# Transformer block: cross-attention, retention and a quantised feed-forward layer

A Trainium2 kernel in raw Bass, and a series of changes to it. Each change is traced through the code, then its result is given.

The kernel normalises 8 tiles of 128 tokens, runs cross-attention for 32 sequences over 257 keys, then runs retention and a quantised feed-forward layer tile by tile. The sync queue loads and stores, the tensor engine multiplies and transposes into eight PSUM banks, the scalar engine copies banks out and evaluates exponentials and activations, and the vector and GPSIMD engines do the elementwise work. Each engine has its own program, and named semaphores that count finished instructions are the only order between engines. Buffers such as `probs`, `hq`, `hqT` and the banks are reused on every trip, so each rewrite needs a wait that covers the last reader. The `tail` functions pipeline the token tiles: retention for tile t runs beside the feed-forward work of tile t - 2.

## The inputs

The reference program's inputs, by name, type and shape:

~~~text
x: float32 [32, 32, 512]
ctx_1024: float32 [32, 257, 512]
mask_1x1xSxS2_ik0: int32 [1, 1, 32, 257]
L0_xattn_W_q: float32 [512, 512]
L0_xattn_b_q: float32 [512]
L0_xattn_W_k: float32 [512, 512]
L0_xattn_b_k: float32 [512]
L0_xattn_W_v: float32 [512, 512]
L0_xattn_b_v: float32 [512]
L0_xattn_W_o: float32 [512, 512]
L0_xattn_b_o: float32 [512]
L0_attn_Wq: float32 [512, 512]
L0_attn_Wk: float32 [512, 512]
L0_attn_Wv: float32 [512, 512]
L0_attn_Wg: float32 [512, 512]
L0_attn_bg: float32 [512]
L0_attn_Wo: float32 [512, 512]
L0_attn_bo: float32 [512]
L0_attn_ln_gamma: float32 [512]
L0_attn_ln_beta: float32 [512]
L0_ffn_W1: float32 [2048, 512]
L0_ffn_b1: float32 [2048]
L0_ffn_W2: float32 [512, 2048]
L0_ffn_b2: float32 [512]
~~~

## The kernel

This version passes the check below. Parts that the changes do not touch are left out, as marked.

~~~python
from contextlib import ExitStack
import numpy as np
import concourse.bass as bass
from concourse import mybir
ALU = mybir.AluOpType
ACT = mybir.ActivationFunctionType
AX_X = mybir.AxisListType.X
F32 = mybir.dt.float32
F32R = mybir.dt.float32r
BF16 = mybir.dt.bfloat16
I32 = mybir.dt.int32
RADD = bass.bass_isa.ReduceOp.add
P = 128
B, S, D = 32, 32, 512
KEYS = 257
KPAD = KEYS + 1
H, DH = 16, 32
C = D // P
HG = P // DH
T = B * S // P
SPT = P // S
FF = 2048
FC = FF // P
SCALE = float(DH) ** -0.5
MASKED = -(2.0 ** 100)
ROUND = 1.5 * 2.0 ** 23
QB = 127.0
ATT_EPS, RET_EPS, QUANT_EPS = 1e-5, 1e-3, 1e-5
BIG = 3.0e38
BASE = 16512
def build_block(nc, x, ctx_t, last_t, mask, ident, decay,
                w_xq, w_xk, w_xv, w_xo, w_q, w_k, w_v, w_g, w_o, w_1, w_2,
                b_xq, b_xk, b_xv, b_xo, b_g, b_o, gamma, beta, b_1, b_2, last_values, out):
    with ExitStack() as stack:
        def sb(name, shape, dt, offset):
            return nc.alloc_sbuf_tensor_at(name, [P] + shape, dt, offset=BASE + offset)
        def pair(name, shape, offset):
            size = 4 * int(np.prod(shape))
            return [sb(f"{name}_{p}", shape, F32R, offset + size * i) for i, p in enumerate(("high", "low"))]
        def sem(name):
            return stack.enter_context(nc.semaphore(name))
        K = 1024
        X = sb("X", [T, D], F32, 0)
# ... lines 44 to 48 left out
        def vec(name, shape):
            nonlocal small_at
            t = sb(name, shape, F32, small_at)
            small_at += -(-4 * int(np.prod(shape)) // 32) * 32
            return t
        def norm_vectors(name, n):
            return vec(name + "_stats", [n, 6]), vec(name + "_moments", [n, 2]), vec(name + "_veps", [n]), vec(name + "_rstd", [n])
# ... lines 56 to 69 left out
        U = 51 * K
        assert small_at <= U
        R = U + 80 * K
        END = 229344 - BASE
        wk, wv = pair("wk", [C, D], U), pair("wv", [C, D], U + 16 * K)
        qT = [sb(f"qT{half}", [C, 512], F32, U + (32 + 16 * half) * K) for half in range(2)]
        OT = sb("OT", [C, B * S], F32, U + 64 * K)
# ... lines 77 to 120 left out
        bank = [stack.enter_context(nc.psum_tensor(f"bank{i}", [P, 512], F32)) for i in range(8)]
        bank_b = {i: bank[i][:, :].bitcast(BF16) for i in (0, 5, 6)}
        x_landed, ident_landed, small_landed = (
            [sem(f"x{k}_landed") for k in range(T // 2)], sem("ident_landed"), sem("small_landed"))
        stage_landed = [sem("stage0_landed"), sem("stage1_landed")]
        weights_high, weights_low = sem("weights_high"), sem("weights_low")
        placed_landed = {"v": sem("v_landed"), "g": sem("g_landed")}
        placed_high, placed_low, b1_landed = sem("placed_high"), sem("placed_low"), sem("b1_landed")
        inputs_set, exponents_set, residual_biased = sem("inputs_set"), sem("exponents_set"), sem("residual_biased")
        x_stats, x_moments, x_veps, x_rstd = sem("x_stats"), sem("x_moments"), sem("x_veps"), sem("x_rstd")
        x_scaled, x_turned, xT_high, xT_low = sem("x_scaled"), sem("x_turned"), sem("xT_high"), sem("xT_low")
        last_projected, last_kept, last_stored = sem("last_projected"), sem("last_kept"), sem("last_stored")
        q_projected, q_kept = sem("q_projected"), sem("q_kept")
        context_landed, context_high, context_split = sem("context_landed"), sem("context_high"), sem("context_split")
        last_landed, queries_picked = [sem("last0_landed"), sem("last1_landed")], sem("queries_picked")
        keys_projected, keys_kept = sem("keys_projected"), sem("keys_kept")
        values_projected, values_kept = sem("values_projected"), sem("values_kept")
        scores_ready, scores_masked, exps_ready = sem("scores_ready"), sem("scores_masked"), sem("exps_ready")
        sums_inverted, mixed_summed = sem("sums_inverted"), sem("mixed_summed")
        probs_turned, probs_kept = sem("probs_turned"), sem("probs_kept")
        last_weighed, mixed, mixed_kept = sem("last_weighed"), sem("mixed"), sem("mixed_kept")
        mixed_turned, OT_kept = sem("mixed_turned"), sem("OT_kept")
        ffn_landed = [sem("ffn0_landed"), sem("ffn1_landed")]
        ffn_summed, ffn_step, ffn_scaled = sem("ffn_summed"), sem("ffn_step"), sem("ffn_scaled")
        o_high, o_low, o_projected, o_added = sem("o_high"), sem("o_low"), sem("o_projected"), sem("o_added")
# ... lines 146 to 157 left out
        y_stats, y_moments, y_veps, y_rstd = sem("y_stats"), sem("y_moments"), sem("y_veps"), sem("y_rstd")
        y_scaled, y_step, y_rounded, y_ready = sem("y_scaled"), sem("y_step"), sem("y_rounded"), sem("y_ready")
        y_turned, yT_kept = sem("y_turned"), sem("yT_kept")
        hidden, h_biased, h_active = sem("hidden"), sem("h_biased"), sem("h_active")
        h_step, h_rounded, h_ready = sem("h_step"), sem("h_rounded"), sem("h_ready")
        h_measured = sem("h_measured")
        h_turned, hT_kept = sem("h_turned"), sem("hT_kept")
        ffn_projected, ffn_biased, out_ready, stored = (
            sem("ffn_projected"), sem("ffn_biased"), sem("out_ready"), sem("stored"))
        block = stack.enter_context(nc.Block())
        def later(n):
            return not isinstance(n, int) or n >= 1
        def hold(dve, place, signal, value):
            dve.wait_ge(signal, value)
            dve.memset(carrier[:, place:place + 1], 0.0)
        def chunked(w):
            return w.rearrange("(c p) n -> p c n", p=P)
# ... lines 175 to 189 left out
        def staged_ready(eng, n):
            eng.wait_ge(stage_landed[n % 2], 16 * (n // 2 + 1))
        O_BANK = (0, 1, 7)
        QKVG_BANK = (0, 1, 3, 2)
        S_BANK = (5, 6, 3, 1)
        UP_BANK = (5, 6, 3, 4)
        @block.sync
        def _(sp):
            def load_weight(n):
                if n >= 2:
                    sp.wait_ge(weights_low, n - 1)
                    if n == 4:
                        sp.wait_ge(last_projected, 1)
                sp.dma_start(stage[n % 2][:, :, :], chunked(staged_weights[n][0])).then_inc(stage_landed[n % 2], 16)
            def load_tokens(k):
                part = slice(2 * k, 2 * k + 2)
                sp.dma_start(X[:, part, :], x.rearrange("(t p) d -> p t d", p=P)[:, part, :]).then_inc(x_landed[k], 16)
            load_tokens(0)
            load_tokens(1)
            load_weight(0)
            load_tokens(2)
            load_tokens(3)
            load_weight(1)
            load_weight(2)
            sp.wait_ge(inputs_set, 2)
            sp.dma_start(raw[:, :, 0:KEYS], ctx_t[:, :, 0, :].rearrange("c p k -> p c k")).then_inc(context_landed, 16)
            sp.wait_ge(last_kept, 2 * C - 1)
            sp.dma_start(last_values, vlast[0:B, :].rearrange("b (j w) -> b j w", j=HG)).then_inc(last_stored, 16)
            sp.wait_ge(last_stored, 16)
            def load_last(b, par):
                sp.dma_start(v_last[par][:, :, :],
                             last_values[bass.ds(b, 1), :, :].rearrange("b j w -> (b j) w").unsqueeze(1).broadcast_to(
                                 [HG, S, C * DH])).then_inc(last_landed[par], 16)
            load_last(0, 0)
            def load(b, par):
                sp.wait_ge(context_split, b)
                sp.dma_start(raw[:, :, 0:KEYS],
                             ctx_t[:, :, bass.ds(b, 1), :].rearrange("c p b k -> p c (b k)")).then_inc(context_landed, 16)
                if later(b - 1):
                    sp.wait_ge(last_weighed, b - 1)
                load_last(b, par)
            load(1, 1)
            with sp.Fori(1, B // 2) as i:
                load(2 * i, 0)
                load(2 * i + 1, 1)
            sp.wait_ge(ffn_step, 24)
            load_weight(3)
            load_weight(4)
            sp.wait_ge(queries_picked, B)
            for w, n in ((w_v, "v"), (w_g, "g")):
                sp.dma_start(placed[n][:, :, :], chunked(w)).then_inc(placed_landed[n], 16)
            load_weight(5)
            load_weight(6)
            sp.wait_ge(OT_kept, B)
            for dst, src in tail_rows:
                sp.dma_start(dst, src).then_inc(rows_landed, 16)
            sp.wait_ge(o_projected, T)
            sp.dma_start(row_b1[:, :], b_1.unsqueeze(0).broadcast_to([P, FF])).then_inc(b1_landed, 16)
            with sp.Fori(0, T) as t:
                sp.wait_ge(out_ready, t + 1)
                sp.dma_start(out[bass.ds(t * P, P), :], X[:, bass.ds(t, 1), :].rearrange("p t d -> p (t d)")).then_inc(stored, 16)
            sp.wait_ge(stored, 16 * T)
        @block.tensor
        def _(pe):
            def turn_x(t):
                pe.wait_ge(x_scaled, t + 1)
                if t >= 2:
                    pe.wait_ge(xT_low, t - 1)
# ... lines 258 to 277 left out
            project_queries(3)
            pe.wait_ge(small_landed, 16 * len(small))
            project_queries(4)
            project_queries(5)
# ... lines 282 to 299 left out
            def project_values(b, par, half):
                pe.wait_ge(keys_kept, 4 * b + 2 + half)
                product(pe, bank[1 + half][:, :], lambda i, c: ctxs[par][i][:, c, half * P:(half + 1) * P],
                        lambda j, c: wv[j][:, c, :]).then_inc(values_projected, 1)
            def score_inputs(b):
                pe.wait_ge(queries_picked, b + 1)
                pe.wait_ge(keys_kept, 4 * b + 4)
            def score(b, par):
                for g in range(C):
                    for r in range(HG):
                        rows, place = slice(DH * r, DH * (r + 1)), (r + g) % HG
                        last = pe.matmul(bank[4 + g][S * place:S * (place + 1), 0:KEYS], qs[par][rows, g, :],
                                         kT[rows, g, :], start=True, stop=True)
                    last.then_inc(scores_ready, 1)
            def turn(b):
                pe.wait_ge(exps_ready, 4 * b + 4)
                for half in range(2):
                    for g in range(C):
                        last = pe.transpose(bank[4 + half][:, g * P:(g + 1) * P],
                                            probs[:, g, half * P:(half + 1) * P], idf[:, :])
                    last.then_inc(probs_turned, 1)
            def mix(b, par):
# ... lines 322 to 333 left out
            def turn_mixed(b):
                pe.wait_ge(mixed_kept, b + 1)
                pe.transpose(bank[3][:, P:2 * P], o_sb[:, :, :].rearrange("p g w -> p (g w)"), idf[:, :]).then_inc(mixed_turned, 1)
            def sequence(b, par):
                project_keys(b, par)
                if later(b - 1):
                    turn_mixed(b - 2)
                project_values(b, par, 0)
                if later(b):
                    turn(b - 1)
                project_values(b, par, 1)
                score_inputs(b)
                if later(b):
                    mix(b - 1, 1 - par)
                score(b, par)
# ... lines 349 to 378 left out
            def project_tokens(t, n, ffn=True):
                if isinstance(t, int) and t == 0:
                    pe.wait_ge(*((weights_low, 5), (weights_low, 6), (placed_low, 1), (placed_low, 2))[n])
                    if n < 2:
                        pe.wait_ge(o_added, T - 1 + n)
                if n == 0:
                    pe.wait_ge(tT_low, t + 1)
                    if ffn:
                        pe.wait_ge(yT_kept, t - 1)
                if n == 1 and later(t):
                    pe.wait_ge(s_decayed, 4 * t)
                if n == 2 and ffn:
                    pe.wait_ge(h_biased, 4 * (t - 2) + 3)
                if n == 3 and later(t):
                    pe.wait_ge(gT_low, t)
                product(pe, bank[QKVG_BANK[n]][:, :], lambda i, c: tT[i][:, c, :],
                        lambda j, c: wt["qkvg"[n]][j][:, c, :]).then_inc(t_projected, 1)
            def turn_queries_keys(t):
                for n, source in enumerate((q_sb, k_sb)):
                    pe.wait_ge(qkv_kept, 3 * t + 1 + n)
                    for c in range(C):
                        last = pe.transpose(bank[n][:, c * P:(c + 1) * P], source[:, c * P:(c + 1) * P], idf[:, :])
                    last.then_inc(qk_turned, 1)
            def retention_scores(t, down, more):
                pe.wait_ge(tqT_kept, t + 1)
                pe.wait_ge(tkT_kept, t + 1)
                pe.wait_ge(qkv_kept, 3 * t + 3)
                if down and more:
                    pe.wait_ge(hT_kept, 2 * (t - 2) + 2)
                for g in range(C):
                    for j in range(HG):
                        rows = slice(DH * j, DH * (j + 1))
                        last = pe.matmul(bank[S_BANK[j]][:, g * P:(g + 1) * P], tkT[rows, g, :], tqT[rows, g, :],
                                         start=True, stop=True)
                        if g == C - 1:
                            last.then_inc(s_ready, 1)
# ... lines 415 to 431 left out
            def turn_gated(t):
                pe.wait_ge(r_gated, t + 1)
                for c in range(C):
                    last = pe.transpose(bank[2][:, c * P:(c + 1) * P], r_sb[:, c * P:(c + 1) * P], idf[:, :])
                last.then_inc(g_turned, 1)
            def project_gated(t, to, ffn=True):
                pe.wait_ge(gT_low, t + 1)
                if isinstance(t, int) and t == 0:
                    pe.wait_ge(weights_low, 7)
                if ffn:
                    pe.wait_ge(h_biased, 4 * t)
                product(pe, bank[to][:, :], lambda i, c: gT[i][:, c, :],
                        lambda j, c: wt["o"][j][:, c, :]).then_inc(r_projected, 1)
            def turn_quantised(t):
                pe.wait_ge(y_ready, t + 1)
                for c in range(C):
                    last = pe.transpose(bank_b[0][:, c * P:(c + 1) * P], yq[:, c * P:(c + 1) * P], idb[:, :])
                last.then_inc(y_turned, 1)
            def feed_up(t, quarters):
                pe.wait_ge(yT_kept, t + 1)
                for n in quarters:
# ... lines 453 to 455 left out
                    last.then_inc(hidden, 1)
            def turn_hidden(t):
                for half in range(2):
                    pe.wait_ge(h_ready, 2 * t + 1 + half)
                    for c in range(FC // 2):
                        f = half * FC // 2 + c
                        last = pe.transpose(bank_b[5 + half][:, c * P:(c + 1) * P], hq[:, f * P:(f + 1) * P], idb[:, :])
                    last.then_inc(h_turned, 1)
            def feed_down(t, chunks=range(FC), to=7):
                for f in chunks:
                    if f % (FC // 2) == 0:
                        pe.wait_ge(hT_kept, 2 * t + 1 + f // (FC // 2))
                    last = pe.matmul(bank[to][:, :], hqT[:, f, :], w2q[:, f, :], start=(f == 0), stop=(f == FC - 1))
                if chunks[-1] == FC - 1:
                    last.then_inc(ffn_projected, 1)
            def tail(t, back=True, down=True, more=True):
                project_tokens(t, 0, down)
                project_tokens(t, 1, down)
                if back:
                    turn_gated(t - 1)
                project_tokens(t, 2, down)
                if back:
                    project_gated(t - 1, 4, down)
                turn_queries_keys(t)
                if down and more:
                    turn_hidden(t - 2)
                project_tokens(t, 3, down)
                retention_scores(t, down, more)
                if down and more:
                    feed_down(t - 2)
                if more:
                    turn_tokens(t + 1)
# ... lines 488 to 522 left out
        def _(act):
            act.dma_start(idf[:, :], ident).then_inc(ident_landed, 16)
            for dst, src in small:
                act.dma_start(dst, src).then_inc(small_landed, 16)
            def split_weight(n):
                staged_ready(act, n)
                act.activation(staged_weights[n][1][0][:, :, :], stage[n % 2][:, :, :], ACT.Copy).then_inc(weights_high, 1)
            def x_high(t):
                act.wait_ge(x_turned, t + 1)
                act.activation(xT[t // C][0][:, :, t % C * P:(t % C + 1) * P], bank[t % 2][:, :].rearrange("p (c n) -> p c n", c=C),
                               ACT.Copy).then_inc(xT_high, 1)
            def keep_queries(n):
                half, g = n // C, n % C
                act.wait_ge(q_projected, n + 1)
                act.activation(qT[half][:, g, :], bank[4 + n % 4][:, :], ACT.Identity,
                               bias=bxq[:, g:g + 1]).then_inc(q_kept, 1)
            for t in range(C):
                x_high(t)
                if t == 1:
                    split_weight(0)
            act.wait_ge(small_landed, 16 * len(small))
            for k in range(2):
                keep_queries(k)
# ... lines 546 to 554 left out
            for g in range(C):
                to = vlast[0:B, :].rearrange("b (j g w) -> b g j w", j=HG, g=C)[:, g, :, :]
                of = bank[3][0:B, :].rearrange("b (g j w) -> b g j w", g=C, j=HG)[:, g, :, :]
                act.activation(to[:, g:HG, :], of[:, 0:HG - g, :], ACT.Copy).then_inc(last_kept, 1)
                if g:
                    act.activation(to[:, 0:g, :], of[:, HG - g:HG, :], ACT.Copy).then_inc(last_kept, 1)
            keep_queries(6)
            keep_queries(7)
            def keep_keys(b, m):
                act.wait_ge(keys_projected, 4 * b + m + 1)
                act.activation(kT[:, m, :], bank[m % 3][:, 0:KEYS], ACT.Identity,
                               bias=bxk[:, m:m + 1]).then_inc(keys_kept, 1)
            def exponentiate(b, g):
                act.wait_ge(scores_masked, 4 * b + g + 1)
                act.activation(probs[:, g, :], probs[:, g, :], ACT.Exp, bias=nmax[:, g:g + 1], scale=-1.0,
                               accum_out=rowsum[:, g:g + 1]).then_inc(exps_ready, 1)
            def keep_values(b, par, half):
                act.wait_ge(values_projected, 2 * b + half + 1)
                act.activation(vals[:, par, half, :], bank[1 + half][:, :], ACT.Copy).then_inc(values_kept, 1)
            def keep_turned(b):
                for half in range(2):
                    act.wait_ge(probs_turned, 2 * b + half + 1)
                    act.activation(pT[:, half, :, :], bank[4 + half][:, :].rearrange("p (g n) -> p g n", g=C), ACT.Copy).then_inc(probs_kept, 1)
            def sequence(b, par):
                if later(b):
                    exponentiate(b - 1, 0)
                    exponentiate(b - 1, 1)
                keep_keys(b, 0)
                if later(b):
                    exponentiate(b - 1, 2)
                    exponentiate(b - 1, 3)
                for m in range(1, C):
                    keep_keys(b, m)
                keep_values(b, par, 0)
                if later(b):
                    keep_turned(b - 1)
                keep_values(b, par, 1)
            def sum_magnitudes(n, k):
                act.wait_ge(ffn_landed[k], 8 * (n - k) + 16)
                flat = stage[k][:, :, :].rearrange("p c n -> p (c n)")
                act.activation(flat, flat, ACT.Abs,
                               accum_out=w_sums[:, :, :].rearrange("p m c -> p (m c)")[:, bass.ds(n, 1)]).then_inc(ffn_summed, 1)
# ... lines 597 to 610 left out
            def tokens_high(t):
                act.wait_ge(t_turned, t + 1)
                act.activation(tT[0][:, :, :], bank[2][:, :].rearrange("p (c n) -> p c n", c=C), ACT.Copy).then_inc(tT_high, 1)
            def output_high(k):
                part = slice(256 * k, 256 * k + 256)
                if k == T // 2 - 1:
                    act.wait_ge(OT_kept, B)
                act.activation(oT[0][:, :, part], OT[:, :, part], ACT.Copy).then_inc(o_high, 1)
            def split_placed(n):
                act.wait_ge(placed_landed[n], 16)
                act.activation(wt[n][0][:, :, :], placed[n][:, :, :], ACT.Copy).then_inc(placed_high, 1)
# ... lines 622 to 638 left out
            def keep_projected(t, n):
                act.wait_ge(t_projected, 4 * t + n + 1)
                act.activation((q_sb, k_sb, v_sb)[n][:, :], bank[QKVG_BANK[n]][:, :], ACT.Copy).then_inc(qkv_kept, 1)
            def keep_queries_keys(t):
                for n, (to, kept) in enumerate(((tqT, tqT_kept), (tkT, tkT_kept))):
                    act.wait_ge(qk_turned, 2 * t + n + 1)
                    act.activation(to[:, :, :], bank[n][:, :].rearrange("p (c n) -> p c n", c=C), ACT.Copy).then_inc(kept, 1)
            def activate_hidden(t, n):
                act.wait_ge(h_biased, 4 * t + n + 1)
                part = h_sb[:, n * 512:(n + 1) * 512]
                act.activation(part, part, ACT.Gelu).then_inc(h_active, 1)
            def gated_high(t):
                act.wait_ge(g_turned, t + 1)
                act.activation(gT[0][:, :, :], bank[2][:, :].rearrange("p (c n) -> p c n", c=C), ACT.Copy,
                               scale=0.5).then_inc(gT_high, 1)
            def keep_hidden(t, half):
                act.wait_ge(h_turned, 2 * t + half + 1)
                act.activation(hqT[:, half * FC // 2:(half + 1) * FC // 2, :],
                               bank_b[5 + half][:, :].rearrange("p (c n) -> p c n", n=P), ACT.Copy).then_inc(hT_kept, 1)
            def keep_quantised(t):
                act.wait_ge(y_turned, t + 1)
                act.activation(yqT[:, :, :], bank_b[0][:, 0:D].rearrange("p (c n) -> p c n", c=C), ACT.Copy).then_inc(yT_kept, 1)
            def tail(t, back=True, down=True, more=True):
# ... lines 662 to 664 left out
                keep_projected(t, 0)
                keep_projected(t, 1)
                if back:
                    gated_high(t - 1)
                keep_projected(t, 2)
                keep_queries_keys(t)
                if down and more:
                    keep_hidden(t - 2, 0)
                    keep_hidden(t - 2, 1)
                act.wait_ge(gates_biased, t + 1)
                act.activation(th_sb[:, :], z_sb[:, :], ACT.Tanh, scale=0.5).then_inc(tanh_ready, 1)
                if more:
                    tokens_high(t + 1)
                if back:
                    keep_quantised(t - 1)
# ... lines 680 to 703 left out
        def _(pool):
# ... lines 705 to 709 left out
            def invert_deviation(norm, eps, n, n_moments, moments, veps, rstd, t):
                _, mom, ve, rs = norm
                pool.wait_ge(moments, n_moments)
                pool.tensor_tensor(ve[:, 0:n], mom[:, 0:n, 1], eps[:, 0:n], ALU.add).then_inc(veps, 1)
                pool.wait_ge(veps, t + 1)
                pool.tensor_tensor(rs[:, 0:n], ve[:, 0:n], minus_half[:, 0:n], ALU.pow).then_inc(rstd, 1)
            for k in range(T // 2):
                part = [v[:, 2 * k:2 * k + 2] for v in x_norm]
                invert_deviation(part, eps_ln, 2, 2 * k + 2, x_moments, x_veps, x_rstd, k)
            pool.wait_ge(small_landed, 16 * len(small))
            pool.wait_ge(x_scaled, T)
            pool.tensor_tensor(X[:, :, :], X[:, :, :], row_xo[:, :].unsqueeze(1).broadcast_to([P, T, D]),
                               ALU.add).then_inc(residual_biased, 1)
            pool.wait_ge(q_kept, 2 * C)
            def pick_queries(b, par, half):
# ... lines 725 to 732 left out
            def load_chunk(n):
                to = stage[n % 2][:, :, :] if chunks[n].ndim == 3 else flat[n % 2]
                pool.dma_start(to, chunks[n]).then_inc(ffn_landed[n % 2], 16)
            def chunk_ready(n):
                pool.wait_ge(ffn_landed[n % 2], 16 * (n // 2 + 1))
            def pass_chunk(n):
                pool.wait_ge(ffn_summed, n + 1)
                load_chunk(n + 2)
# ... lines 741 to 750 left out
            def quantise_chunk(n, between):
# ... lines 752 to 754 left out
                to = w1q[:, m, :] if m < C else w2q[:, 4 * (m - C):4 * (m - C + 1), :].rearrange("p f d -> p (f d)")
                pool.tensor_scalar(at, at, w_inv[:, m // C:m // C + 1], ROUND, ALU.mult, ALU.add).then_inc(ffn_step, 1)
                pool.wait_ge(ffn_step, 3 * m + 1)
                pool.tensor_scalar(at, at, ROUND, 1.0, ALU.subtract, ALU.min).then_inc(ffn_step, 1)
                pool.wait_ge(ffn_step, 3 * m + 2)
                between()
                pool.tensor_scalar(to, at, -1.0, None, ALU.max).then_inc(ffn_step, 1)
                pool.wait_ge(ffn_step, 3 * m + 3)
                if n + 2 < 16:
# ... lines 764 to 781 left out
            def add_bias(t):
                pool.wait_ge(t_scaled, t + 1)
                at = X[:, bass.ds(t, 1), :].rearrange("p t d -> p (t d)")
                pool.tensor_tensor(at, at, row_bo[:, :], ALU.add).then_inc(t_rebiased, 1)
            def deviations(t):
                invert_deviation(t_norm, eps_ln, 1, t + 2, t_moments, t_veps, t_rstd, t + 1)
# ... lines 788 to 790 left out
            invert_deviation(t_norm, eps_ln, 1, 1, t_moments, t_veps, t_rstd, 0)
            pool.wait_ge(rows_landed, 16 * len(tail_rows))
            add_bias(0)
            invert_deviation(t_norm, eps_ln, 1, 2, t_moments, t_veps, t_rstd, 1)
# ... lines 795 to 802 left out
        def _(dve):
            def split_weight(n):
                dve.wait_ge(weights_high, n + 1)
                high, low = staged_weights[n][1]
                dve.tensor_tensor(low[:, :, :], stage[n % 2][:, :, :], high[:, :, :].bitcast(F32),
                                  ALU.subtract).then_inc(weights_low, 1)
# ... lines 809 to 815 left out
            def scale_x(t):
# ... lines 817 to 820 left out
                dve.tensor_scalar(xn[:, t % 2, :], X[:, t, :], x_norm[1][:, t, 0:1], x_norm[3][:, t:t + 1],
                                  ALU.subtract, ALU.mult).then_inc(x_scaled, 1)
            def x_low(t):
                dve.wait_ge(xT_high, t + 1)
# ... lines 825 to 847 left out
            x_low(3)
            dve.wait_ge(small_landed, 16 * len(small))
            dve.wait_ge(ident_landed, 16)
            dve.tensor_scalar(mbias_early[:, :], mask_i[:, :], 0, MASKED, ALU.is_equal, ALU.mult).then_inc(inputs_set, 1)
            dve.tensor_copy(idb[:, :], idf[:, :]).then_inc(inputs_set, 1)
            measure_x(2)
# ... lines 854 to 870 left out
            def mask_scores(b, g):
                if g == 0 and later(b):
                    hold(dve, 5, last_weighed, b)
                hold(dve, g, scores_ready, 4 * b + g + 1)
                dve.tensor_tensor_reduce(out=probs[:, g, :], in0=bank[4 + g][:, 0:KEYS], in1=mbias[:, :], scale=-SCALE,
                                         scalar=BIG, op0=ALU.add, op1=ALU.min,
                                         accum_out=nmax[:, g:g + 1]).then_inc(scores_masked, 1)
            def invert_sums(b):
                dve.wait_ge(exps_ready, 4 * b + 4)
                dve.reciprocal(rrow[:, :], rowsum[:, :]).then_inc(sums_inverted, 1)
            def weigh_last(b, par, nth):
                dve.wait_ge(last_landed[par], 16 * nth + 16)
                if later(b):
                    dve.wait_ge(mixed_kept, b)
                hold(dve, 6, exps_ready, 4 * b + 4)
                dve.tensor_tensor(last_part[:, :, :], v_last[par][:, :, :],
                                  probs[:, :, KEYS - 1:KEYS].broadcast_to([P, C, DH]), ALU.mult).then_inc(last_weighed, 1)
            def keep_mixed(b):
                dve.wait_ge(last_weighed, b + 1)
                dve.wait_ge(mixed, b + 1)
                dve.tensor_tensor(o_sb[:, :, :], last_part[:, :, :], bank[3][:, 0:P].rearrange("p (g w) -> p g w", g=C),
                                  ALU.add).then_inc(mixed_summed, 1)
                dve.wait_ge(sums_inverted, b + 1)
                dve.wait_ge(mixed_summed, b + 1)
                dve.tensor_tensor(o_sb[:, :, :], o_sb[:, :, :], rrow[:, :].unsqueeze(2).broadcast_to([P, C, DH]),
                                  ALU.mult).then_inc(mixed_kept, 1)
            def keep_output(b):
                dve.wait_ge(mixed_turned, b + 1)
                dve.tensor_tensor(OT[:, :, bass.ds(b * S, S)], bank[3][:, P:2 * P].rearrange("p (j q) -> p j q", j=HG),
                                  bxv[:, :].unsqueeze(2).broadcast_to([P, HG, S]), ALU.add).then_inc(OT_kept, 1)
            def sequence(b, par, nth, more=True):
                if later(b):
                    for g in range(C):
                        mask_scores(b - 1, g)
                if later(b):
                    invert_sums(b - 1)
                if later(b - 1):
                    keep_output(b - 2)
                if more:
                    split_context(b + 1, 1 - par)
                else:
                    split_weight(3)
                if later(b):
                    weigh_last(b - 1, 1 - par, nth + par - 1)
                    keep_mixed(b - 1)
# ... lines 916 to 922 left out
            def tile(t):
                return X[:, bass.ds(t, 1), :].rearrange("p t d -> p (t d)")
            def moments_of(source, norm, stats, moments, n, place):
                dve.bn_stats(norm[0][:, 0, :], source).then_inc(stats, 1)
                hold(dve, place, stats, n)
                dve.bn_aggr(norm[1][:, 0, :], norm[0][:, 0, :]).then_inc(moments, 1)
            def measure_tokens(t):
                moments_of(tile(t), t_norm, t_stats, t_moments, t + 1, 4)
            def scale_tokens(t):
                dve.wait_ge(t_rstd, t + 1)
                dve.tensor_scalar(tn[:, :], tile(t), t_norm[1][:, 0, 0:1], t_norm[3][:, 0:1],
                                  ALU.subtract, ALU.mult).then_inc(t_scaled, 1)
            def tokens_low(t):
                dve.wait_ge(tT_high, t + 1)
                dve.tensor_tensor(tT[1][:, :, :], bank[2][:, :].rearrange("p (c n) -> p c n", c=C),
                                  tT[0][:, :, :].bitcast(F32), ALU.subtract).then_inc(tT_low, 1)
            def output_low(k):
                dve.wait_ge(o_high, k + 1)
                part = slice(256 * k, 256 * k + 256)
                dve.tensor_tensor(oT[1][:, :, part], OT[:, :, part], oT[0][:, :, part].bitcast(F32),
                                  ALU.subtract).then_inc(o_low, 1)
# ... lines 944 to 948 left out
            def add_output(t):
                dve.wait_ge(o_projected, t + 1)
                dve.tensor_tensor(X[:, t, :], X[:, t, :], bank[O_BANK[t % 3]][:, :], ALU.add).then_inc(o_added, 1)
            dve.wait_ge(values_projected, 2 * B)
            output_low(0)
            for g in range(C):
                mask_scores(B - 1, g)
            keep_output(B - 2)
            output_low(1)
            invert_sums(B - 1)
            weigh_last(B - 1, 1, B // 2 - 1)
            output_low(2)
            add_output(0)
            add_output(1)
            keep_mixed(B - 1)
            split_weight(4)
# ... lines 965 to 981 left out
            def quantiser(scales, step, n, weight):
                dve.wait_ge(step, 4 * n + 1)
                dve.tensor_scalar(scales[:, 1:2], scales[:, 0:1], QUANT_EPS, 1.0 / QB, ALU.max, ALU.mult).then_inc(step, 1)
                dve.wait_ge(step, 4 * n + 2)
                dve.reciprocal(scales[:, 2:3], scales[:, 1:2]).then_inc(step, 1)
                dve.tensor_scalar(scales[:, 3:4], scales[:, 1:2], w_scale[:, weight:weight + 1], None, ALU.mult).then_inc(step, 1)
                dve.wait_ge(step, 4 * n + 4)
            def measure_normed(t):
                moments_of(tile(t), y_norm, y_stats, y_moments, t + 1, 5)
            def quantise_tokens(t):
                dve.wait_ge(y_rstd, t + 1)
                dve.tensor_scalar(y_sb[:, :], tile(t), y_norm[1][:, 0, 0:1], y_norm[3][:, 0:1],
                                  ALU.subtract, ALU.mult).then_inc(y_scaled, 1)
                dve.wait_ge(y_scaled, t + 1)
                dve.tensor_reduce(y_quant[:, 0:1], y_sb[:, :], AX_X, ALU.max, apply_absolute_value=True).then_inc(y_step, 1)
                quantiser(y_quant, y_step, t, 0)
                dve.tensor_scalar(y_sb[:, :], y_sb[:, :], y_quant[:, 2:3], ROUND, ALU.mult, ALU.add).then_inc(y_rounded, 1)
                dve.wait_ge(y_rounded, t + 1)
                dve.tensor_scalar(yq[:, :], y_sb[:, :], ROUND, QB, ALU.subtract, ALU.min).then_inc(y_ready, 1)
            def bias_hidden(t, n):
                part = slice(n * 512, (n + 1) * 512)
                dve.wait_ge(hidden, 4 * t + n + 1)
                dve.scalar_tensor_tensor(out=h_sb[:, part], in0=bank[UP_BANK[n]][:, :], scalar=y_quant[:, 3:4],
                                         in1=row_b1[:, part], op0=ALU.mult, op1=ALU.add).then_inc(h_biased, 1)
            def gate(t):
                dve.wait_ge(t_projected, 4 * t + 4)
                dve.tensor_tensor(z_sb[:, :], bank[QKVG_BANK[3]][:, :], row_bg[:, :], ALU.add).then_inc(gates_biased, 1)
            def finish_gate(t):
                dve.wait_ge(tanh_ready, t + 1)
                dve.scalar_tensor_tensor(out=z_sb[:, :], in0=th_sb[:, :], scalar=1.0, in1=z_sb[:, :],
                                         op0=ALU.add, op1=ALU.mult).then_inc(gates_ready, 1)
            def decay_scores(t):
                for j in range(HG):
                    dve.wait_ge(s_ready, 4 * t + j + 1)
                    dve.tensor_tensor(s_sb[:, j, :, :], bank[S_BANK[j]][:, :].rearrange("p (c n) -> p c n", c=C),
                                      dec[:, j, :, :], ALU.mult).then_inc(s_decayed, 1)
            def measure_part(t, n, parts):
                size = FF // parts
                dve.wait_ge(h_active, 4 * t + (n + 1) * 4 // parts)
                dve.tensor_reduce(h_max[:, n:n + 1], h_sb[:, n * size:(n + 1) * size], AX_X, ALU.max,
                                  apply_absolute_value=True).then_inc(h_measured, 1)
            def scale_hidden(t, parts, measured, scales):
                dve.wait_ge(h_measured, measured)
                dve.tensor_reduce(scales[:, 0:1], h_max[:, 0:parts], AX_X, ALU.max).then_inc(h_step, 1)
                quantiser(scales, h_step, t, 1)
            def quantise_hidden(t, half, scales=h_quant):
                part = slice(half * FF // 2, (half + 1) * FF // 2)
                dve.tensor_scalar(h_sb[:, part], h_sb[:, part], scales[:, 2:3], ROUND, ALU.mult, ALU.add).then_inc(h_rounded, 1)
                dve.wait_ge(h_rounded, 2 * t + half + 1)
                dve.tensor_scalar(hq[:, part], h_sb[:, part], ROUND, QB, ALU.subtract, ALU.min).then_inc(h_ready, 1)
            def scale_retained(t):
                dve.wait_ge(r_turned, t + 1)
                moments_of(bank[7][:, :], r_norm, r_stats, r_moments, t + 1, 6)
                dve.wait_ge(r_moments, t + 1)
                dve.scalar_tensor_tensor(out=r_sb[:, :], in0=bank[7][:, :], scalar=r_norm[1][:, 0, 0:1],
                                         in1=row_gamma[:, :], op0=ALU.subtract, op1=ALU.mult).then_inc(r_scaled, 1)
            def gate_retained(t):
                dve.wait_ge(r_rstd, t + 1)
                dve.wait_ge(r_scaled, t + 1)
                dve.scalar_tensor_tensor(out=r_sb[:, :], in0=r_sb[:, :], scalar=r_norm[3][:, 0:1],
                                         in1=row_beta[:, :], op0=ALU.mult, op1=ALU.add).then_inc(r_shifted, 1)
                dve.wait_ge(r_shifted, t + 1)
                dve.wait_ge(gates_ready, t + 1)
                dve.tensor_tensor(r_sb[:, :], r_sb[:, :], z_sb[:, :], ALU.mult).then_inc(r_gated, 1)
            def add_forward(t, part=h_sb[:, 0:D], scales=h_quant, place=7):
                dve.wait_ge(ffn_projected, t + 1)
                dve.scalar_tensor_tensor(out=part, in0=bank[place][:, :], scalar=scales[:, 3:4],
                                         in1=row_b2[:, :], op0=ALU.mult, op1=ALU.add).then_inc(ffn_biased, 1)
                dve.wait_ge(ffn_biased, t + 1)
                dve.tensor_tensor(tile(t), tile(t), part, ALU.add).then_inc(out_ready, 1)
                dve.wait_ge(out_ready, t + 1)
            def gated_low(t):
# ... lines 1054 to 1057 left out
            def add_retained(t, place):
                dve.wait_ge(r_projected, t + 1)
                dve.wait_ge(t_rebiased, t + 1)
                dve.tensor_tensor(tile(t), tile(t), bank[place][:, :], ALU.add).then_inc(r_added, 1)
                hold(dve, 7, r_added, t + 1)
            def tail(t, back=True, down=True, more=True):
                if back:
                    scale_retained(t - 1)
# ... lines 1066 to 1097 left out
            dve.wait_ge(o_added, T)
            dve.wait_ge(rows_landed, 16 * len(tail_rows))
            tail(0, back=False, down=False)
            dve.wait_ge(b1_landed, 16)
# ... lines 1102 to 1104 left out
            tail(T - 1, more=False)
            dve.wait_ge(h_ready, 2 * (T - 2))
            bias_hidden(T - 2, 0)
            bias_hidden(T - 2, 1)
# ... lines 1109 to 1112 left out
            measure_part(T - 2, 0, 4)
            measure_part(T - 2, 1, 4)
            gated_low(T - 1)
            measure_part(T - 2, 2, 4)
            measure_part(T - 2, 3, 4)
            scale_hidden(T - 2, 4, 2 * (T - 2) + 4, last_quant)
            dve.wait_ge(h_turned, 2 * (T - 2))
            quantise_hidden(T - 2, 0, last_quant)
            add_retained(T - 1, 1)
            measure_normed(T - 1)
            quantise_hidden(T - 2, 1, last_quant)
            quantise_tokens(T - 1)
            add_forward(T - 3, part=r_sb[:, :])
            dve.wait_ge(h_ready, 2 * (T - 1))
            for n in range(4):
                bias_hidden(T - 1, n)
# ... lines 1129 to 1147 left out
    def by_place(a):
        heads = a.reshape(C, HG, DH, -1)
        return np.stack([np.stack([heads[g, (p - g) % HG] for g in range(C)]) for p in range(HG)]).reshape(D, -1)
# ... lines 1151 to 1163 left out
def kernel(**inputs):
# ... lines 1165 to 1168 left out
    args = {n: nc.dram_tensor(f"in_{n}", a.shape, mybir.dt.from_np(a.dtype), kind="ExternalInput").ap()
            for n, a in arrays.items()}
    last_values = nc.dram_tensor("last_values", (B, HG, C * DH), F32, kind="Internal").ap()
    out = nc.dram_tensor("out", (B * S, D), F32, kind="ExternalOutput").ap()
# ... lines 1173 to 1176 left out
~~~

## The check

Each version is built for the chip and then run in the instruction-level simulator with its race detector on. The run must end, and the outputs must be finite and agree with the reference within bounds. A version can fail by a data race (a PSUM bank conflict among them), a semaphore race, a deadlock, NaN or inf, wrong values, a read of memory that it has not written, or a refusal by the build. The simulator fills memory that was never written with NaN and refuses most reads of bytes that still belong to an earlier tile.

## Change 1, to the kernel above

~~~diff
--- before.py
+++ after.py
@@ -161,7 +161,7 @@
         hidden, h_biased, h_active = sem("hidden"), sem("h_biased"), sem("h_active")
         h_step, h_rounded, h_ready = sem("h_step"), sem("h_rounded"), sem("h_ready")
         h_measured = sem("h_measured")
-        h_turned, hT_kept = sem("h_turned"), sem("hT_kept")
+        h_turned, hT_kept, hT_landed = sem("h_turned"), sem("hT_kept"), [sem("hT0_landed"), sem("hT1_landed")]
         ffn_projected, ffn_biased, out_ready, stored = (
             sem("ffn_projected"), sem("ffn_biased"), sem("out_ready"), sem("stored"))
         block = stack.enter_context(nc.Block())
@@ -193,6 +193,7 @@
         QKVG_BANK = (0, 1, 3, 2)
         S_BANK = (5, 6, 3, 1)
         UP_BANK = (5, 6, 3, 4)
+        TURNED = T - 3
         @block.sync
         def _(sp):
             def load_weight(n):
@@ -245,9 +246,22 @@
                 sp.dma_start(dst, src).then_inc(rows_landed, 16)
             sp.wait_ge(o_projected, T)
             sp.dma_start(row_b1[:, :], b_1.unsqueeze(0).broadcast_to([P, FF])).then_inc(b1_landed, 16)
-            with sp.Fori(0, T) as t:
+            def turn_hidden(t):
+                if later(t):
+                    sp.wait_ge(ffn_projected, t)
+                for half in range(2):
+                    sp.wait_ge(h_ready, 2 * t + 1 + half)
+                    sp.dma_start_transpose(hqT[:, half * FC // 2:(half + 1) * FC // 2, :],
+                                           hq[:, half * FF // 2:(half + 1) * FF // 2]).then_inc(hT_landed[half], 16)
+            def store(t):
                 sp.wait_ge(out_ready, t + 1)
                 sp.dma_start(out[bass.ds(t * P, P), :], X[:, bass.ds(t, 1), :].rearrange("p t d -> p (t d)")).then_inc(stored, 16)
+            for t in range(TURNED):
+                turn_hidden(t)
+                if t:
+                    store(t - 1)
+            with sp.Fori(TURNED - 1, T) as t:
+                store(t)
             sp.wait_ge(stored, 16 * T)
         @block.tensor
         def _(pe):
@@ -403,8 +417,6 @@
                 pe.wait_ge(tqT_kept, t + 1)
                 pe.wait_ge(tkT_kept, t + 1)
                 pe.wait_ge(qkv_kept, 3 * t + 3)
-                if down and more:
-                    pe.wait_ge(hT_kept, 2 * (t - 2) + 2)
                 for g in range(C):
                     for j in range(HG):
                         rows = slice(DH * j, DH * (j + 1))
@@ -464,7 +476,10 @@
             def feed_down(t, chunks=range(FC), to=7):
                 for f in chunks:
                     if f % (FC // 2) == 0:
-                        pe.wait_ge(hT_kept, 2 * t + 1 + f // (FC // 2))
+                        if isinstance(t, int) and t >= TURNED:
+                            pe.wait_ge(hT_kept, 2 * (t - TURNED) + 1 + f // (FC // 2))
+                        else:
+                            pe.wait_ge(hT_landed[f // (FC // 2)], 16 * t + 16)
                     last = pe.matmul(bank[to][:, :], hqT[:, f, :], w2q[:, f, :], start=(f == 0), stop=(f == FC - 1))
                 if chunks[-1] == FC - 1:
                     last.then_inc(ffn_projected, 1)
@@ -477,8 +492,6 @@
                 if back:
                     project_gated(t - 1, 4, down)
                 turn_queries_keys(t)
-                if down and more:
-                    turn_hidden(t - 2)
                 project_tokens(t, 3, down)
                 retention_scores(t, down, more)
                 if down and more:
@@ -652,7 +665,7 @@
                 act.activation(gT[0][:, :, :], bank[2][:, :].rearrange("p (c n) -> p c n", c=C), ACT.Copy,
                                scale=0.5).then_inc(gT_high, 1)
             def keep_hidden(t, half):
-                act.wait_ge(h_turned, 2 * t + half + 1)
+                act.wait_ge(h_turned, 2 * (t - TURNED) + half + 1)
                 act.activation(hqT[:, half * FC // 2:(half + 1) * FC // 2, :],
                                bank_b[5 + half][:, :].rearrange("p (c n) -> p c n", n=P), ACT.Copy).then_inc(hT_kept, 1)
             def keep_quantised(t):
@@ -668,9 +681,6 @@
                     gated_high(t - 1)
                 keep_projected(t, 2)
                 keep_queries_keys(t)
-                if down and more:
-                    keep_hidden(t - 2, 0)
-                    keep_hidden(t - 2, 1)
                 act.wait_ge(gates_biased, t + 1)
                 act.activation(th_sb[:, :], z_sb[:, :], ACT.Tanh, scale=0.5).then_inc(tanh_ready, 1)
                 if more:
@@ -1028,6 +1038,9 @@
                 part = slice(half * FF // 2, (half + 1) * FF // 2)
                 dve.tensor_scalar(h_sb[:, part], h_sb[:, part], scales[:, 2:3], ROUND, ALU.mult, ALU.add).then_inc(h_rounded, 1)
                 dve.wait_ge(h_rounded, 2 * t + half + 1)
+                if half == 0 and later(t) and not (isinstance(t, int) and t > TURNED):
+                    dve.wait_ge(hT_landed[0], 16 * t)
+                    dve.wait_ge(hT_landed[1], 16 * t)
                 dve.tensor_scalar(hq[:, part], h_sb[:, part], ROUND, QB, ALU.subtract, ALU.min).then_inc(h_ready, 1)
             def scale_retained(t):
                 dve.wait_ge(r_turned, t + 1)
@@ -1116,7 +1129,7 @@
             measure_part(T - 2, 2, 4)
             measure_part(T - 2, 3, 4)
             scale_hidden(T - 2, 4, 2 * (T - 2) + 4, last_quant)
-            dve.wait_ge(h_turned, 2 * (T - 2))
+            dve.wait_ge(h_turned, 2)
             quantise_hidden(T - 2, 0, last_quant)
             add_retained(T - 1, 1)
             measure_normed(T - 1)
~~~

For tiles before `TURNED`, the transposes of `hq` into `hqT` move from the tensor engine and scalar copies to DMA transposes on the sync queue, with waits and counts rebased. Two things are to be checked: whether `hq` and `hqT` are rewritten only after the `hT_landed` transposes and `feed_down` have finished reading them, and whether the rebased `h_turned` and `hT_kept` counts match at every wait from tile `TURNED` on.

`quantise_hidden` writes `hq`. For tiles 0 to 4 two sync-queue transposes read it, each adding 16 to its own `hT_landed`. Tile t's first write now follows waits for `16 * t` on both semaphores, so the transposes of all t earlier tiles have landed. The guard includes t = `TURNED` = 5, where it asks for 80.

`feed_down` reads `hqT` after `16 * t + 16` per half, and its last matmul raises `ffn_projected`. The sync queue waits for `ffn_projected` of t before it overwrites `hqT` with tile t. The Trainium skill's page "TensorE: Matmul & The Clock Gate" has matmuls complete in program order, so tile t - 1 has been consumed. Tile 5's scalar copies into `hqT` await `h_turned`, raised behind `feed_down(4)` on the tensor engine.

In `tail`, `feed_down(t - 2)` needs `more`, so its last tile there is 4. `h_turned` and `hT_kept` therefore start from zero at tile 5. `keep_hidden` awaits 1 and 2 of `h_turned` for that tile, and `feed_down` awaits 1 and 2 of `hT_kept`. Before tile 6 enters `hq`, `dve.wait_ge(h_turned, 2)` covers both transposes of tile 5. The wait dropped from `retention_scores` guarded bank reads that `tail` no longer makes.

Verdict: it passes the check.

Result: the version passed the check.

## Change 2, to the kernel above

~~~diff
--- before.py
+++ after.py
@@ -136,7 +136,7 @@
         keys_projected, keys_kept = sem("keys_projected"), sem("keys_kept")
         values_projected, values_kept = sem("values_projected"), sem("values_kept")
         scores_ready, scores_masked, exps_ready = sem("scores_ready"), sem("scores_masked"), sem("exps_ready")
-        sums_inverted, mixed_summed = sem("sums_inverted"), sem("mixed_summed")
+        sums_inverted, probs_ready = sem("sums_inverted"), sem("probs_ready")
         probs_turned, probs_kept = sem("probs_turned"), sem("probs_kept")
         last_weighed, mixed, mixed_kept = sem("last_weighed"), sem("mixed"), sem("mixed_kept")
         mixed_turned, OT_kept = sem("mixed_turned"), sem("OT_kept")
@@ -312,7 +312,7 @@
                                          kT[rows, g, :], start=True, stop=True)
                     last.then_inc(scores_ready, 1)
             def turn(b):
-                pe.wait_ge(exps_ready, 4 * b + 4)
+                pe.wait_ge(probs_ready, 4 * b + 4)
                 for half in range(2):
                     for g in range(C):
                         last = pe.transpose(bank[4 + half][:, g * P:(g + 1) * P],
@@ -875,35 +875,48 @@
                 dve.tensor_tensor_reduce(out=probs[:, g, :], in0=bank[4 + g][:, 0:KEYS], in1=mbias[:, :], scale=-SCALE,
                                          scalar=BIG, op0=ALU.add, op1=ALU.min,
                                          accum_out=nmax[:, g:g + 1]).then_inc(scores_masked, 1)
-            def invert_sums(b):
-                dve.wait_ge(exps_ready, 4 * b + 4)
-                dve.reciprocal(rrow[:, :], rowsum[:, :]).then_inc(sums_inverted, 1)
+            def invert_sums(b, pair_):
+                dve.wait_ge(exps_ready, 4 * b + 2 * pair_ + 2)
+                part = slice(2 * pair_, 2 * pair_ + 2)
+                dve.reciprocal(rrow[:, part], rowsum[:, part]).then_inc(sums_inverted, 1)
+            def normalise(b, g):
+                dve.wait_ge(sums_inverted, 2 * b + g // 2 + 1)
+                dve.tensor_scalar(probs[:, g, :], probs[:, g, :], rrow[:, g:g + 1], None, ALU.mult).then_inc(probs_ready, 1)
             def weigh_last(b, par, nth):
                 dve.wait_ge(last_landed[par], 16 * nth + 16)
                 if later(b):
                     dve.wait_ge(mixed_kept, b)
-                hold(dve, 6, exps_ready, 4 * b + 4)
+                hold(dve, 6, probs_ready, 4 * b + 4)
                 dve.tensor_tensor(last_part[:, :, :], v_last[par][:, :, :],
                                   probs[:, :, KEYS - 1:KEYS].broadcast_to([P, C, DH]), ALU.mult).then_inc(last_weighed, 1)
             def keep_mixed(b):
                 dve.wait_ge(last_weighed, b + 1)
                 dve.wait_ge(mixed, b + 1)
                 dve.tensor_tensor(o_sb[:, :, :], last_part[:, :, :], bank[3][:, 0:P].rearrange("p (g w) -> p g w", g=C),
-                                  ALU.add).then_inc(mixed_summed, 1)
-                dve.wait_ge(sums_inverted, b + 1)
-                dve.wait_ge(mixed_summed, b + 1)
-                dve.tensor_tensor(o_sb[:, :, :], o_sb[:, :, :], rrow[:, :].unsqueeze(2).broadcast_to([P, C, DH]),
-                                  ALU.mult).then_inc(mixed_kept, 1)
+                                  ALU.add).then_inc(mixed_kept, 1)
             def keep_output(b):
                 dve.wait_ge(mixed_turned, b + 1)
                 dve.tensor_tensor(OT[:, :, bass.ds(b * S, S)], bank[3][:, P:2 * P].rearrange("p (j q) -> p j q", j=HG),
                                   bxv[:, :].unsqueeze(2).broadcast_to([P, HG, S]), ALU.add).then_inc(OT_kept, 1)
+            def softmax(b):
+                invert_sums(b, 0)
+                normalise(b, 0)
+                normalise(b, 1)
+                invert_sums(b, 1)
+                normalise(b, 2)
+                normalise(b, 3)
             def sequence(b, par, nth, more=True):
                 if later(b):
                     for g in range(C):
                         mask_scores(b - 1, g)
                 if later(b):
-                    invert_sums(b - 1)
+                    invert_sums(b - 1, 0)
+                    normalise(b - 1, 0)
+                    normalise(b - 1, 1)
+                if later(b):
+                    invert_sums(b - 1, 1)
+                    normalise(b - 1, 2)
+                    normalise(b - 1, 3)
                 if later(b - 1):
                     keep_output(b - 2)
                 if more:
@@ -955,7 +968,7 @@
                 mask_scores(B - 1, g)
             keep_output(B - 2)
             output_low(1)
-            invert_sums(B - 1)
+            softmax(B - 1)
             weigh_last(B - 1, 1, B // 2 - 1)
             output_low(2)
             add_output(0)
~~~

The softmax division moves from `o_sb` in `keep_mixed` to `probs`, which new `normalise` calls scale in place, counted by `probs_ready`. Two things are to be checked: whether `turn` and `weigh_last` read `probs` only after all four `normalise` writes of that sequence have completed, and whether each `normalise` reads `rrow` columns inverted from that sequence's finished `rowsum`, under the new `sums_inverted` and `exps_ready` counts.

Each `normalise(b, g)` adds one to `probs_ready`, four per sequence, so 4b + 4 is reached only when all four in-place writes of sequence b are complete. `turn(b)` waits for that count, and `weigh_last` has `hold(dve, 6, probs_ready, 4 * b + 4)` ahead of its read. For b = 31, `softmax(B - 1)` supplies the last four, and 4 × 32 = 128 is the count awaited. The next writer of `probs`, `mask_scores`, still waits for `last_weighed`, and for `scores_ready` from a `score` queued behind `turn`.

`invert_sums` waits for `exps_ready` of 4b + 2, then 4b + 4. The scalar engine exponentiates g = 0 to 3 in that order, so each pair of `rowsum` columns and `probs` rows is finished. `sums_inverted` rises twice per sequence, and `2 * b + g // 2 + 1` asks for the first rise at g = 0, 1 and the second at g = 2, 3.

`rowsum` is rewritten only after `scores_masked` of the next sequence, which follows the hold on `last_weighed`. Both terms that `keep_mixed` adds come from scaled `probs`, so the quotient is the same.

Verdict: it passes the check.

Result: the version passed the check.

## Change 3, on top of change 2

~~~diff
--- before.py
+++ after.py
@@ -886,7 +886,7 @@
                 dve.wait_ge(last_landed[par], 16 * nth + 16)
                 if later(b):
                     dve.wait_ge(mixed_kept, b)
-                hold(dve, 6, probs_ready, 4 * b + 4)
+                hold(dve, 6, exps_ready, 4 * b + 4)
                 dve.tensor_tensor(last_part[:, :, :], v_last[par][:, :, :],
                                   probs[:, :, KEYS - 1:KEYS].broadcast_to([P, C, DH]), ALU.mult).then_inc(last_weighed, 1)
             def keep_mixed(b):
~~~

The `hold` in `weigh_last` waits for `exps_ready` in place of `probs_ready`, with the same count. Two things are to be checked: whether every `normalise` write to column `KEYS - 1` of `probs` is complete before `weigh_last` reads it, and whether some other wait between `softmax(B - 1)`, or the calls in `sequence`, and that read orders the two vector instructions.

`normalise(b, 2)` and `normalise(b, 3)` write their `probs` rows, column `KEYS - 1` included, after the second reciprocal, and their completion is counted only by `probs_ready`. `weigh_last` reads that column for all four g. Its hold now asks for `exps_ready` of 4b + 4, a scalar-engine count that `invert_sums(b, 1)` awaited before either write was issued.

After `softmax(B - 1)` the next call is `weigh_last`. Its other waits are `last_landed`, a load, and `mixed_kept` of b, the preceding sequence's mix. The last `sequence`, with `more` false, has `keep_output`, whose `mixed_turned` belongs to an older sequence, and `split_weight(3)`, which waits for `weights_high`. None of these covers the multiplies of the second pair, so the read of `probs` races with them.

The Trainium skill's page "VectorE: DVE Perf Modes" says that queue order and the drain do not make a same-engine read after write safe. It also measured that one intervening vector instruction removes the stale read, and the hold's memset is one, so a chip may escape harm here. The race detector still asks for a wait that covers these writes.

Verdict: it fails with a data race.

Result: the version failed with a data race.

~~~text
RaceCondition: Single-core race (core 0)
READ(probs_122) without proper synchronization with prior op WRITE(probs_122) which is DVE instruction #809, but this READ is only synchronized with DVE instructions through #808.
Prior Instruction I-3180 : DVE TensorScalarPtr wait:S[sums_inverted]>=62 out=[dt.float32@probs_122_set+514:[[1028, 128], [1, 257]]] in=[dt.float32@probs_122_set+514:[[1028, 128], [1, 257]], dt.float32@rrow_76_set+2:[[4, 128], [1, 1]]] op0=AluOpType.mult reverse0=False op1=AluOpType.bypass reverse1=False apply_transpose=False is_tensor_scalar_addr=False is_scalar_tensor_tensor=False is_tensor_tensor_scan=False negate_second_output=False  update:S[probs_ready]++1
[cut]
~~~

## Change 4, on top of change 1

~~~diff
--- before.py
+++ after.py
@@ -665,7 +665,7 @@
                 act.activation(gT[0][:, :, :], bank[2][:, :].rearrange("p (c n) -> p c n", c=C), ACT.Copy,
                                scale=0.5).then_inc(gT_high, 1)
             def keep_hidden(t, half):
-                act.wait_ge(h_turned, 2 * (t - TURNED) + half + 1)
+                act.wait_ge(h_turned, 2 * t + half + 1)
                 act.activation(hqT[:, half * FC // 2:(half + 1) * FC // 2, :],
                                bank_b[5 + half][:, :].rearrange("p (c n) -> p c n", n=P), ACT.Copy).then_inc(hT_kept, 1)
             def keep_quantised(t):
~~~

The wait in `keep_hidden` is counted from tile 0, `2 * t + half + 1`, in place of from tile `TURNED`. Two things are to be checked: whether `h_turned` reaches that value for each tile passed to `keep_hidden`, given which tiles the tensor engine's `turn_hidden` still handles, and whether `hT_kept` then reaches the counts that `feed_down` awaits.

`T` is 32 × 32 / 128 = 8 and `TURNED` is 5. `h_turned` is raised only by the tensor engine's `turn_hidden`, twice per tile, and in the version it starts from `tail` no longer makes that call: tiles 0 to 4 go through the sync queue and raise `hT_landed`. Tiles 5, 6 and 7 can bring `h_turned` to 6 at most. For tile 5, `keep_hidden` now waits for `2 * 5 + 0 + 1` = 11, which is never reached.

`hT_kept` is raised only by the copy that follows that wait, so it stays at 0. `feed_down` for tile 5 takes the branch `t >= TURNED` and waits for `2 * (t - TURNED) + 1` = 1.

The circle closes there. The scalar engine stands at 11 of `h_turned`, which only the tensor engine can raise. The tensor engine stands at 1 of `hT_kept`, which only the scalar engine can raise. `ffn_projected` then stays at 5, so `add_forward` for tile 5 never raises `out_ready` to 6, and the sync queue stops in `store`. No engine can go on.

Verdict: it deadlocks.

Result: the version deadlocked.

~~~text
DeadlockException: Deadlock detected!
simulate(): machine quiescent with 61 timeline(s) still parked — deadlock:
  core 0 I-1845: parked on DeviceAcquire { device: Engine { engine: PE, component: WAIT_STAGE }, role: OTHER, parts: DeviceParts { mask: 65535, mode: 0 } }
  core 0 I-1845: parked on SemWait { wait: SyncWait { sync_type: semaphore, id: 215, ant_name: Some("hT_kept"), wait_mode: sem_ge_imm, wait_value: Some(1), wait_reg: None }, receive_overhead_ns: 29 }
  core 0 I-1846: parked on DeviceAcquire { device: Engine { engine: PE, component: WAIT_STAGE }, role: OTHER, parts: DeviceParts { mask: 65535, mode: 0 } }
  core 0 I-1847: parked on DeviceAcquire { device: Engine { engine: PE, component: WAIT_STAGE }, role: OTHER, parts: DeviceParts { mask: 65535, mode: 0 } }
[cut]
~~~

## Change 5, to the kernel above

~~~diff
--- before.py
+++ after.py
@@ -403,8 +403,6 @@
                 pe.wait_ge(tqT_kept, t + 1)
                 pe.wait_ge(tkT_kept, t + 1)
                 pe.wait_ge(qkv_kept, 3 * t + 3)
-                if down and more:
-                    pe.wait_ge(hT_kept, 2 * (t - 2) + 2)
                 for g in range(C):
                     for j in range(HG):
                         rows = slice(DH * j, DH * (j + 1))
~~~

The tensor engine's wait for `hT_kept` at the head of `retention_scores` is removed. Two things are to be checked: whether `keep_hidden(t - 2, 0)` and `keep_hidden(t - 2, 1)` have finished reading `bank_b[5]` and `bank_b[6]` before `retention_scores` writes those banks, and whether the waits on `tqT_kept`, `tkT_kept` and `qkv_kept`, or those in `project_tokens(t, 3, down)`, imply that order.

In `tail` the tensor engine issues `turn_hidden(t - 2)`, then `project_tokens(t, 3, down)`, then `retention_scores(t, down, more)`. The first writes `bank_b[5]` and `bank_b[6]`, and `keep_hidden` on the scalar engine copies them into `hqT`, raising `hT_kept`. `S_BANK` is (5, 6, 3, 1), so the very first matmul of `retention_scores`, with g = 0 and j = 0, writes bank 5. The next `hT_kept` wait is in `feed_down`, behind these matmuls.

The scalar engine's order in `tail` is `keep_projected(t, 2)`, `keep_queries_keys(t)`, `keep_hidden(t - 2, 0)`, `keep_hidden(t - 2, 1)`. `qkv_kept` of 3t + 3 is raised by the first of these, and `tqT_kept` and `tkT_kept` by the second. All three counts come from instructions queued ahead of both `keep_hidden` calls. `project_tokens(t, 3, down)` waits for `gT_low` of t, which concerns the gated tile t - 1.

The copy out of bank 5 and the score matmul into it are therefore unordered. The Trainium skill's page "PSUM — Partial Sum Buffer" makes two engines on one bank and quadrant a collision, with wrong data for the reader; here the scores can also replace hidden values not yet copied.

Verdict: it fails with a data race.

Result: the version failed with a data race.

~~~text
PsumBankConflict: PSUM bank conflict (core 0): PE WRITE(bank5) and the earlier Activation READ(bank5) both use PSUM bank 5, partitions 0-31, and nothing orders them: the earlier instruction is Activation instruction #468 and engine PE is only synchronized with Activation instructions through #467. Two engines may not access one 2048-byte PSUM bank within the same 32-partition quadrant at the same time, reads included and whether or not their bytes overlap (here partitions 0-127 on Activation and 0-127 on PE): the bank is one single-ported RAM per partition and the hardware does not arbitrate. On trn2 the NEFF runs to completion and NRT reports TRAINIUM_NC_ERROR_TYPE_PSUM_COLLISION (NRT_EXEC_COMPLETED_WITH_ERR, code 1004), a colliding read can return corrupted data and a colliding Activation or DVE write is mostly dropped; measured for every pairing of a PE write, an Activation read or write and a DVE read or write in one block, clean across quadrants and across banks. Order the two with a semaphore wait, or put them on different banks. (neuron-cc's scheduler fences such pairs, in a pass concourse does not run; Tile serializes the accesses to each PSUM bank.)
[cut]
~~~
